# Deeper product ring, paid for by staging the start-up weights inside the broadcast-x buffer

A Trainium2 kernel in raw Bass, reviewed for correctness before it was run.

## The reference

~~~python
import numpy as np
import jax
import jax.numpy as jnp
def _softmax(x, axis=-1):
    return jax.nn.softmax(x, axis=axis)
def _gelu(x):
    return jax.nn.gelu(x, approximate=True)
def _silu(x):
    return jax.nn.silu(x)
def _sigmoid(x):
    return jax.nn.sigmoid(x)
def _layernorm(x, axis=-1, eps=1e-05):
    m = jnp.mean(x, axis=axis, keepdims=True)
    v = jnp.var(x, axis=axis, keepdims=True)
    return (x - m) / jnp.sqrt(v + eps)
def _scatter_add(tgt, idx, src, axis=0):
    return tgt.at[idx].add(src)
def _segment_sum(src, seg, n):
    return jax.ops.segment_sum(src, seg, n)
kernel_name = 'mk_rec_standalone_d1_rec_r8_418a83'
def setup_inputs(seed: int=0):
    np.random.seed(seed)
    _w = jnp.asarray
    def _rec_inputs():
        import jax
        import jax.numpy as jnp
        _rk = jax.random.key(seed)
        r_x = 8.71811e-05 + 1.00005 * jax.random.normal(jax.random.fold_in(_rk, 1), (2048, 39, 16), jnp.float32)
        return r_x
    r_x = _rec_inputs()
    def _L0_rec_setup():
        import jax, jax.numpy as jnp
        import numpy as np
        B, F, D = (1024, 39, 16)
        HIDDEN = [128, 128, 128]
        def _cin(x, Ws, bs):
            F0 = x.shape[1]
            h = x
            outs = []
            n = len(Ws)
            for i, (W, b) in enumerate(zip(Ws, bs)):
                L = W.shape[-1]
                Fk = h.shape[1]
                Wr = W.reshape(F0, Fk, L)
                z = jnp.einsum('bfd,bgd->bfgd', x, h)
                cur = jax.nn.relu(jnp.einsum('bfgd,fgl->bld', z, Wr) + b[None, :, None])
                if i != n - 1:
                    h = cur[:, :L // 2]
                    direct = cur[:, L // 2:]
                else:
                    direct = cur
                outs.append(direct)
            return jnp.concatenate(outs, axis=1).sum(-1)
        key = jax.random.key(seed)
        ks = jax.random.split(key, 8)
        x = jax.random.normal(ks[0], (B, F, D), dtype=jnp.float32)
        field_nums = [F]
        Ws, bs = ([], [])
        for i, L in enumerate(HIDDEN):
            fan_in = field_nums[0] * field_nums[-1]
            lim = np.sqrt(6.0 / fan_in)
            Ws.append(jax.random.uniform(ks[1 + i], (fan_in, L), jnp.float32, -lim, lim))
            bs.append(jnp.zeros((L,), jnp.float32))
            field_nums.append(L // 2)
        return {'x': x, 'W0': Ws[0], 'W1': Ws[1], 'W2': Ws[2], 'b0': bs[0], 'b1': bs[1], 'b2': bs[2]}
    _L0_rec_all = _L0_rec_setup()
    _L0_rec_in = {k: v for k, v in _L0_rec_all.items() if k in ('W0', 'W1', 'W2', 'b0', 'b1', 'b2')}
    del _L0_rec_all
    return {'r_x': r_x, 'L0_rec_W0': _L0_rec_in['W0'], 'L0_rec_W1': _L0_rec_in['W1'], 'L0_rec_W2': _L0_rec_in['W2'], 'L0_rec_b0': _L0_rec_in['b0'], 'L0_rec_b1': _L0_rec_in['b1'], 'L0_rec_b2': _L0_rec_in['b2']}
def reference(r_x, L0_rec_W0, L0_rec_W1, L0_rec_W2, L0_rec_b0, L0_rec_b1, L0_rec_b2):
    import jax
    import jax.numpy as jnp
    def _L0_rec_ref(x, W0, W1, W2, b0, b1, b2):
        import jax, jax.numpy as jnp
        import numpy as np
        B, F, D = (1024, 39, 16)
        HIDDEN = [128, 128, 128]
        def _cin(x, Ws, bs):
            F0 = x.shape[1]
            h = x
            outs = []
            n = len(Ws)
            for i, (W, b) in enumerate(zip(Ws, bs)):
                L = W.shape[-1]
                Fk = h.shape[1]
                Wr = W.reshape(F0, Fk, L)
                z = jnp.einsum('bfd,bgd->bfgd', x, h)
                cur = jax.nn.relu(jnp.einsum('bfgd,fgl->bld', z, Wr) + b[None, :, None])
                if i != n - 1:
                    h = cur[:, :L // 2]
                    direct = cur[:, L // 2:]
                else:
                    direct = cur
                outs.append(direct)
            return jnp.concatenate(outs, axis=1).sum(-1)
        return _cin(x, [W0, W1, W2], [b0, b1, b2])
    y = _L0_rec_ref(r_x, L0_rec_W0, L0_rec_W1, L0_rec_W2, L0_rec_b0, L0_rec_b1, L0_rec_b2)
    return y
_drawn_inputs = setup_inputs
def setup_inputs(seed=0):
    import zlib
    import numpy as np
    out = dict(_drawn_inputs(seed))
    spreads = {'L0_rec_b0': (0.0, 0.1), 'L0_rec_b1': (0.0, 0.1), 'L0_rec_b2': (0.0, 0.1)}
    factors = {}
    for name, (base, spread) in spreads.items():
        noise = np.random.default_rng([zlib.crc32(name.encode()), seed]).standard_normal(out[name].shape)
        drawn = base * np.exp(spread * noise) if base else spread * noise
        out[name] = jnp.asarray(drawn.astype(out[name].dtype))
    for name, factor in factors.items():
        out[name] = (out[name] * factor).astype(out[name].dtype)
    return out
~~~

## The kernel before

This version passed the check below.

~~~python
import concourse.bass as bass
from concourse import mybir
from contextlib import ExitStack
F = 39
D = 16
B = 2048
L = 128
H = L // 2
NCOL = 512
BB = NCOL // D
NBLK = B // BB
KS = 3
P0 = KS * F
T0 = 7
K0_LAST = (20 - KS * (T0 - 1)) * F
T1 = (F + 1) // 2
XP = 64 + F
G0, G1 = 4, T1 // 2
SLOTS = list(range(2 * G1 + G0))
S_L0, S_L2 = G1, G1 + G0
LAST_SLOTS = [s for s in SLOTS if not S_L0 <= s < S_L2]
FIRST_SLOTS = [s for s in SLOTS if S_L0 <= s < S_L2]
RING = 4
SUB_DVE = [2, 4, 6, 8, 11, 16, 18, 20, 22]
SUB_POOL = [1, 3, 5, 7, 9, 12, 13, 15, 17, 19, 21, 23]
SPLIT = sorted(SUB_DVE + SUB_POOL)
NBC = G0 + G1
BC_AFTER = [4, 5, 6, 7] + [12 + j for j in range(G1)]
SUB_LAG = 2
ACT_EVAC_AT = [[], [], [], [], [], [], [], [0], [], [], [], [], [], [], [],
               [4], [5], [6], [7], [8], [9], [10], [11], [12, 13]]
ACT_RELU_L2_AT, ACT_X_AT, ACT_RELU_L1_AT, ACT_RELU_L0_AT = 3, 9, 13, 17
DVE_SUM_L2_AT, DVE_SUM_L1_AT = 6, 18
POOL_X_AT = 11
def executed(slots, c, s):
    first = len([p for p in slots if p in FIRST_SLOTS])
    upto = len([p for p in slots if p <= s])
    if isinstance(c, int) and c == -1:
        return len([p for p in slots if p in FIRST_SLOTS and p <= s])
    skipped = first if isinstance(c, int) and c == NBLK - 1 and s >= S_L2 else 0
    return c * len(slots) + (first + upto - skipped)
def place(s, last):
    return (len(FIRST_SLOTS) + s - (G0 if last and s >= S_L2 else 0)) % RING
def tiles_of(s):
    if s < S_L0:
        return [2 * s, 2 * s + 1]
    if s < S_L2:
        g = s - S_L0
        return [0] if g == 0 else [2 * g - 1, 2 * g]
    return [2 * (s - S_L2), 2 * (s - S_L2) + 1]
def build(nc, x_t, w0a_d, w0b_d, w1_d, w2_d, eye_d, b0_d, b1_d, b2_d, y_d):
    fp32 = mybir.dt.float32
    f32r = mybir.dt.float32r
    ALU = mybir.AluOpType
    ACT = mybir.ActivationFunctionType
    AX = mybir.AxisListType
    with ExitStack() as ctx:
        def sb(name, shape, dt=fp32):
            return ctx.enter_context(nc.sbuf_tensor(name, shape, dt))
        def sem(name):
            return ctx.enter_context(nc.semaphore(name))
        w_f = [sb("w0_f", [P0, T0, L]), sb("w1_f", [128, T1, L]), sb("w2_f", [128, T1, L])]
        w_h = [sb("w0_h", [P0, T0, L], f32r), sb("w1_h", [128, T1, L], f32r), sb("w2_h", [128, T1, L], f32r)]
        w_l = [sb("w0_l", [P0, T0, L], f32r), sb("w1_l", [128, T1, L], f32r), sb("w2_l", [128, T1, L], f32r)]
        w0_mirror = sb("w0_mirror", [P0, T0, L])
        eye = sb("eye", [XP, 2 * F + 1])
        pick0 = sb("pick0", [XP, T0 + 1, P0], f32r)
        pick1 = sb("pick1", [XP, T1, 128], f32r)
        bias = sb("bias", [128, 3])
        x_in = sb("x_in", [XP, 2, NCOL])
        x_split = sb("x_split", [XP, 2, NCOL], f32r)
        x_rep = sb("x_rep", [P0, NCOL])
        x_bc = sb("x_bc", [128, T1, NCOL])
        z = sb("z", [128, RING, 2, NCOL])
        z_h = sb("z_h", [128, RING, 2, NCOL], f32r)
        z_l = sb("z_l", [128, RING, 2, NCOL], f32r)
        direct01 = sb("direct01", [128, 2, NCOL])
        direct2 = sb("direct2", [128, NCOL])
        y_sum = sb("y_sum", [128, 2, 2, BB])
        acc = [ctx.enter_context(nc.psum_tensor(f"acc{i}", [128, NCOL], fp32)) for i in range(2)]
        h = [ctx.enter_context(nc.psum_tensor(f"h{i}", [128, NCOL], fp32)) for i in range(2)]
        bc = [ctx.enter_context(nc.psum_tensor(f"bc{i}", [128, 2, NCOL], fp32)) for i in range(2)]
        w0_loaded, w12_loaded, eye_loaded, bias_loaded = (sem("w0_loaded"), sem("w12_loaded"),
                                                          sem("eye_loaded"), sem("bias_loaded"))
        x_cleared = sem("x_cleared")
        w0_summed = sem("w0_summed")
        w_high = sem("w_high")
        w_low = sem("w_low")
        picks_made = sem("picks_made")
        x_loaded = [sem("x_loaded_even"), sem("x_loaded_odd")]
        x_high = sem("x_high")
        x_low = sem("x_low")
        spread = sem("spread")
        evacuated = sem("evacuated")
        h_ready = sem("h_ready")
        acc_drained = sem("acc_drained")
        z_made = sem("z_made")
        zh_made = sem("zh_made")
        zl_dve = sem("zl_dve")
        zl_pool = sem("zl_pool")
        contracted = sem("contracted")
        summed = sem("summed")
        y_stored = [sem("y_stored_even"), sem("y_stored_odd")]
        block = ctx.enter_context(nc.Block())
        def load_x(eng, b, par, used):
            if used:
                eng.wait_ge(x_low, b - 1)
            src = x_t[:, bass.ds(b * NCOL, NCOL)]
            eng.dma_start(x_in[0:F, par, :], src).then_inc(x_loaded[par], 16)
            eng.dma_start(x_in[64:XP, par, :], src).then_inc(x_loaded[par], 16)
        def store_y(eng, c, par):
            eng.wait_ge(summed, 2 * c + 2)
            dst = y_d[:, :, bass.ds(c * BB, BB)].rearrange("a p b -> p a b")
            eng.dma_start(dst, y_sum[:, par, :, :]).then_inc(y_stored[par], 16)
        @block.sync
        def _(sp):
            sp.dma_start(eye[:, :], eye_d).then_inc(eye_loaded, 16)
            sp.wait_ge(x_cleared, 1)
            load_x(sp, 0, 0, False)
            load_x(sp, 1, 1, False)
            sp.dma_start(w_f[1][:, :, :], w1_d).then_inc(w12_loaded, 16)
            sp.wait_ge(w12_loaded, 16)
            sp.dma_start(w_f[2][:, :, :], w2_d).then_inc(w12_loaded, 16)
            def pair(c, last=False):
                for par in range(2):
                    if not last:
                        load_x(sp, c + par + 2, par, True)
                    store_y(sp, c + par, par)
            with sp.Fori(0, NBLK // 2 - 1) as i:
                pair(2 * i)
            pair(NBLK - 2, last=True)
            sp.wait_ge(y_stored[0], 16 * (NBLK // 2))
            sp.wait_ge(y_stored[1], 16 * (NBLK // 2))
        def pe_spread(pe, k, c, par, free):
            if k == 0:
                pe.wait_ge(x_low, c + 2)
            if free == "loop":
                if k < 2:
                    pe.wait_ge(evacuated, (c + 1) * (G1 + 1) - 1 + k)
                if k == 2:
                    pe.wait_ge(evacuated, (c + 1) * (G1 + 1) + 1)
            if k in (2, 3, 4, 5):
                pe.wait_ge(z_made, executed(SLOTS, c, S_L0 + k - 2))
            if free == "first" and k == 2:
                pe.wait_ge(evacuated, 1)
            if k >= 6:
                pe.wait_ge(evacuated, (c + 1) * (G1 + 1) + 1 + k - 5)
            xs = x_split[:, par, :]
            out = bc[k % 2]
            if k == 0:
                for a in range(2):
                    last = nc.tensor.matmul(out[0:P0, a, :], pick0[:, a, :], xs, start=True, stop=True)
            elif k < G0:
                for a, t in enumerate(tiles_of(S_L0 + k)):
                    last = nc.tensor.matmul(out[0:P0, a, :], pick0[:, 1 + t, :], xs, start=True, stop=True)
            else:
                for a, t in enumerate(tiles_of(k - G0)):
                    last = nc.tensor.matmul(out[:, a, :], pick1[:, t, :], xs, start=True, stop=True)
            last.then_inc(spread, 1)
        def pe_contract(pe, c, par, s, last):
            layer = 1 if s < S_L0 else 0 if s < S_L2 else 2
            stage = 3 * c + (1 if layer == 1 else 2 if layer == 0 or last else 3)
            a = acc[(par + (1 if layer == 1 else 0 if layer == 0 or last else 1)) % 2]
            tiles = tiles_of(s)
            n_tiles = T0 if layer == 0 else T1
            if tiles[0] == 0 and not (isinstance(stage, int) and stage < 2):
                pe.wait_ge(acc_drained, stage - 1)
            slot = place(s, last)
            kp = [K0_LAST if layer == 0 and t == T0 - 1 else P0 if layer == 0 else 128 for t in tiles]
            if s not in SPLIT:
                pe.wait_ge(z_made, executed(SLOTS, c, s))
                for j, t in enumerate(tiles):
                    m = nc.tensor.matmul(a[:, :], w_f[layer][0:kp[j], t, :], z[0:kp[j], slot, j, :],
                                         start=(t == 0), stop=(t == n_tiles - 1))
            else:
                pe.wait_ge(zh_made, executed(SPLIT, c, s))
                for j, t in enumerate(tiles):
                    for w in (w_h, w_l):
                        m = nc.tensor.matmul(a[:, :], w[layer][0:kp[j], t, :], z_h[0:kp[j], slot, j, :],
                                             start=(t == 0 and w is w_h), stop=False)
                if s in SUB_DVE:
                    pe.wait_ge(zl_dve, executed(SUB_DVE, c, s))
                else:
                    pe.wait_ge(zl_pool, executed(SUB_POOL, c, s))
                for j, t in enumerate(tiles):
                    m = nc.tensor.matmul(a[:, :], w_h[layer][0:kp[j], t, :], z_l[0:kp[j], slot, j, :],
                                         start=False, stop=(t == n_tiles - 1))
            m.then_inc(contracted, 1)
        @block.tensor
        def _(pe):
            pe.wait_ge(picks_made, 2)
            for k in range(G0):
                pe_spread(pe, k, -1, 0, "first")
            pe.wait_ge(w_high, 1)
            pe.wait_ge(w_low, 1)
            for s in FIRST_SLOTS:
                pe_contract(pe, -1, 1, s, False)
            pe.wait_ge(picks_made, 3)
            for k in range(G0, NBC):
                pe_spread(pe, k, -1, 0, "first")
            def pair(c, free="loop", last=False):
                for par in range(2):
                    end = last and par == 1
                    for s in (LAST_SLOTS if end else SLOTS):
                        if free == "first" and par == 0 and s in (0, S_L2):
                            pe.wait_ge(w_high, 2 if s == 0 else 3)
                            pe.wait_ge(w_low, 2 if s == 0 else 3)
                        pe_contract(pe, c + par, par, s, end)
                        for k in range(NBC):
                            if BC_AFTER[k] == s and not end:
                                pe_spread(pe, k, c + par, (par + 1) % 2, "loop")
            pair(0, free="first")
            with pe.Fori(1, NBLK // 2 - 1) as i:
                pair(2 * i)
            pair(NBLK - 2, last=True)
        def act_split_x(act, b, par, used):
            act.wait_ge(x_loaded[par], 32 * ((b - par) // 2 + 1) if isinstance(b, int) else used)
            nc.scalar.activation(x_split[:, par, :], x_in[:, par, :], ACT.Copy).then_inc(x_high, 1)
        def act_evac(act, c, k):
            act.wait_ge(spread, (c + 1) * NBC + k + 1)
            if k == 0:
                nc.scalar.activation(x_rep[:, :], bc[0][0:P0, 0, :], ACT.Copy).then_inc(evacuated, 1)
            else:
                g = k - G0
                if not (isinstance(c, int) and c == -1):
                    act.wait_ge(z_made, executed(SLOTS, c, S_L2 + g))
                nc.scalar.activation(x_bc[:, 2 * g:2 * g + 2, :], bc[k % 2][:, :, :], ACT.Copy).then_inc(evacuated, 1)
        def act_round(act, c, s, last):
            if s not in SPLIT:
                return
            act.wait_ge(z_made, executed(SLOTS, c, s))
            slot, n = place(s, last), len(tiles_of(s))
            p = P0 if S_L0 <= s < S_L2 else 128
            nc.scalar.activation(z_h[0:p, slot, 0:n, :], z[0:p, slot, 0:n, :], ACT.Copy).then_inc(zh_made, 1)
        def act_relu(act, c, par, layer, last):
            stage = {1: 1, 0: 2, 2: 2 if last else 3}[layer]
            a = acc[(par + stage) % 2]
            end = {1: S_L0 - 1, 0: S_L2 - 1, 2: SLOTS[-1]}[layer]
            act.wait_ge(contracted, executed(SLOTS, c, end))
            blk = (par + 1) % 2 if layer == 0 else par
            if layer < 2:
                for half in range(2):
                    nc.scalar.activation(h[layer][H * half:H * half + H, :], a[0:H, :], ACT.Relu,
                                         bias=bias[0:H, layer:layer + 1]).then_inc(h_ready, 1)
                dst = direct01[H:L, blk, :] if layer == 0 else direct01[0:H, blk, :]
                b = c + 1 if layer == 0 else c
                if not (isinstance(b, int) and b < 2):
                    act.wait_ge(summed, 2 * b - 3)
                nc.scalar.activation(dst, a[H:L, :], ACT.Relu, bias=bias[H:L, layer:layer + 1]).then_inc(acc_drained, 1)
            else:
                if not (isinstance(c, int) and c == 0):
                    act.wait_ge(summed, 2 * c)
                nc.scalar.activation(direct2[:, :], a[:, :], ACT.Relu, bias=bias[:, 2:3]).then_inc(acc_drained, 1)
        @block.scalar
        def _(act):
            act.dma_start(w_f[0][:, :, :], w0a_d).then_inc(w0_loaded, 16)
            act.dma_start(w0_mirror[:, :, :], w0b_d).then_inc(w0_loaded, 16)
            for n, b_d in enumerate((b0_d, b1_d, b2_d)):
                act.dma_start(bias[:, n:n + 1], b_d.rearrange("(p a) -> p a", a=1)).then_inc(bias_loaded, 16)
            act.wait_ge(eye_loaded, 16)
            nc.scalar.activation(pick0[:, 0, :].rearrange("p (k f) -> p k f", f=F),
                                 eye[:, 0:F].unsqueeze(1).to_broadcast([XP, KS, F]), ACT.Copy).then_inc(picks_made, 1)
            nc.scalar.activation(pick0[:, 1:T0 + 1, :].rearrange("p t (k f) -> p (t k) f", f=F),
                                 bass.AP(tensor=eye, offset=0, ap=[[2 * F + 1, XP], [1, T0 * KS], [1, F]]),
                                 ACT.Copy).then_inc(picks_made, 1)
            act_split_x(act, 0, 0, None)
            act.wait_ge(w0_summed, 1)
            nc.scalar.activation(w_h[0][:, :, :], w_f[0][:, :, :], ACT.Copy).then_inc(w_high, 1)
            act_evac(act, -1, 0)
            for s in FIRST_SLOTS:
                act_round(act, -1, s, False)
            act_split_x(act, 1, 1, None)
            act.wait_ge(w12_loaded, 16)
            nc.scalar.activation(w_h[1][:, :, :], w_f[1][:, :, :], ACT.Copy).then_inc(w_high, 1)
            act.wait_ge(bias_loaded, 48)
            act_relu(act, -1, 1, 0, False)
            for k in range(G0, NBC):
                act_evac(act, -1, k)
            act.wait_ge(w12_loaded, 32)
            nc.scalar.activation(w_h[2][:, :, :], w_f[2][:, :, :], ACT.Copy).then_inc(w_high, 1)
            def pair(c, first=False, last=False):
                for par in range(2):
                    end = last and par == 1
                    for s in (LAST_SLOTS if end else SLOTS):
                        act_round(act, c + par, s, end)
                        if s == ACT_RELU_L2_AT and not (first and par == 0):
                            act_relu(act, c + par - 1, (par + 1) % 2, 2, False)
                        if s == ACT_X_AT and not last:
                            act_split_x(act, c + par + 2, par, 16 * c + 64)
                        if s == (S_L0 - 1 if end else ACT_RELU_L1_AT):
                            act_relu(act, c + par, par, 1, end)
                        if s == ACT_RELU_L0_AT and not end:
                            act_relu(act, c + par, par, 0, False)
                        for k in ACT_EVAC_AT[s]:
                            if not end:
                                act_evac(act, c + par, k)
            pair(0, first=True)
            with act.Fori(1, NBLK // 2 - 1) as i:
                pair(2 * i)
            pair(NBLK - 2, last=True)
            act_relu(act, NBLK - 1, 1, 2, True)
        def dve_product(dve, c, s, last):
            slot = place(s, last)
            count = executed(SLOTS, c, s)
            if not (isinstance(count, int) and count <= RING):
                dve.wait_ge(contracted, count - RING)
            if s < S_L0 or s >= S_L2:
                layer = 1 if s < S_L0 else 2
                t = tiles_of(s)[0]
                if layer == 1:
                    dve.wait_ge(evacuated, (c + 1) * (G1 + 1) + 1 - (G1 + 1) + s + 1)
                if t == 0:
                    dve.wait_ge(h_ready, 4 * c + 2 if layer == 1 else 4 * c + 4)
                nc.vector.tensor_tensor(z[:, slot, :, :], x_bc[:, t:t + 2, :],
                                        h[layer - 1][:, :].unsqueeze(1).to_broadcast([128, 2, NCOL]),
                                        ALU.mult).then_inc(z_made, 1)
            else:
                k = s - S_L0
                dve.wait_ge(spread, (c + 1) * NBC + k + 1)
                if k == 0:
                    dve.wait_ge(evacuated, (c + 1) * (G1 + 1) + 1)
                    nc.vector.tensor_tensor(z[0:P0, slot, 0, :], bc[0][0:P0, 1, :], x_rep[:, :],
                                            ALU.mult).then_inc(z_made, 1)
                else:
                    nc.vector.tensor_tensor(z[0:P0, slot, :, :], bc[k % 2][0:P0, :, :],
                                            x_rep[:, :].unsqueeze(1).to_broadcast([P0, 2, NCOL]),
                                            ALU.mult).then_inc(z_made, 1)
        def low_part(eng, engine, done, mine, c, s, last):
            if s not in mine:
                return
            eng.wait_ge(zh_made, executed(SPLIT, c, s))
            slot, n = place(s, last), len(tiles_of(s))
            p = P0 if S_L0 <= s < S_L2 else 128
            engine.tensor_tensor(z_l[0:p, slot, 0:n, :], z[0:p, slot, 0:n, :], z_h[0:p, slot, 0:n, :],
                                 ALU.subtract).then_inc(done, 1)
        def dve_sum(dve, c, par, which, last):
            if which == 0:
                dve.wait_ge(acc_drained, 3 * c + 2)
                if not (isinstance(c, int) and c < 2):
                    dve.wait_ge(y_stored[par], 8 * c - 8 * par)
                src = direct01[:, par, :]
            else:
                dve.wait_ge(acc_drained, 3 * c + (3 if last else 4))
                src = direct2[:, :]
            nc.vector.tensor_reduce(y_sum[:, par, which, :], src.rearrange("p (b d) -> p b d", d=D),
                                    AX.X, ALU.add).then_inc(summed, 1)
        @block.vector
        def _(dve):
            nc.vector.memset(x_in[:, :, :], 0.0).then_inc(x_cleared, 1)
            dve.wait_ge(eye_loaded, 16)
            dve.wait_ge(picks_made, 2)
            nc.vector.tensor_copy(pick1[:, :, :].rearrange("p t (f g) -> p (t f) g", g=H),
                                  eye[:, F:2 * F + 1].unsqueeze(2).to_broadcast([XP, F + 1, H])).then_inc(picks_made, 1)
            dve.wait_ge(w0_loaded, 32)
            nc.vector.tensor_tensor(w_f[0][:, :, :], w_f[0][:, :, :], w0_mirror[:, :, :],
                                    ALU.add).then_inc(w0_summed, 1)
            dve.wait_ge(w_high, 1)
            nc.vector.tensor_tensor(w_l[0][:, :, :], w_f[0][:, :, :], w_h[0][:, :, :],
                                    ALU.subtract).then_inc(w_low, 1)
            for s in FIRST_SLOTS:
                dve_product(dve, -1, s, False)
            for s in FIRST_SLOTS:
                low_part(dve, nc.vector, zl_dve, SUB_DVE, -1, s, False)
            for layer in (1, 2):
                dve.wait_ge(w_high, layer + 1)
                nc.vector.tensor_tensor(w_l[layer][:, :, :], w_f[layer][:, :, :], w_h[layer][:, :, :],
                                        ALU.subtract).then_inc(w_low, 1)
            def pair(c, first=False, last=False):
                for par in range(2):
                    end = last and par == 1
                    slots = LAST_SLOTS if end else SLOTS
                    for n, s in enumerate(slots):
                        if end and s == S_L2:
                            for before in slots[n - SUB_LAG:n]:
                                low_part(dve, nc.vector, zl_dve, SUB_DVE, c + par, before, end)
                        dve_product(dve, c + par, s, end)
                        if end and G1 <= n < G1 + SUB_LAG:
                            pass
                        elif n >= SUB_LAG:
                            low_part(dve, nc.vector, zl_dve, SUB_DVE, c + par, slots[n - SUB_LAG], end)
                        elif not (first and par == 0):
                            low_part(dve, nc.vector, zl_dve, SUB_DVE, c + par - 1, SLOTS[n - SUB_LAG], False)
                        if s == DVE_SUM_L2_AT and not (first and par == 0):
                            dve_sum(dve, c + par - 1, (par + 1) % 2, 1, False)
                        if s == DVE_SUM_L1_AT:
                            dve_sum(dve, c + par, par, 0, end)
            pair(0, first=True)
            with dve.Fori(1, NBLK // 2 - 1) as i:
                pair(2 * i)
            pair(NBLK - 2, last=True)
            for s in LAST_SLOTS[-SUB_LAG:]:
                low_part(dve, nc.vector, zl_dve, SUB_DVE, NBLK - 1, s, True)
            dve_sum(dve, NBLK - 1, 1, 1, True)
        def pool_split_x(pool, b, par, before):
            if before is not None:
                pool.wait_ge(zl_pool, before)
            pool.wait_ge(x_high, b + 1)
            nc.gpsimd.tensor_tensor(x_split[64:XP, par, :], x_in[64:XP, par, :], x_split[64:XP, par, :],
                                    ALU.subtract).then_inc(x_low, 1)
            pool.wait_ge(x_low, b + 1)
        @block.gpsimd
        def _(pool):
            pool_split_x(pool, 0, 0, None)
            for s in FIRST_SLOTS:
                low_part(pool, nc.gpsimd, zl_pool, SUB_POOL, -1, s, False)
            pool_split_x(pool, 1, 1, executed(SUB_POOL, -1, S_L2 - 1))
            def pair(c, last=False):
                for par in range(2):
                    end = last and par == 1
                    for s in (LAST_SLOTS if end else SLOTS):
                        low_part(pool, nc.gpsimd, zl_pool, SUB_POOL, c + par, s, end)
                        if s == POOL_X_AT and not last:
                            pool_split_x(pool, c + par + 2, par, executed(SUB_POOL, c + par, s))
            with pool.Fori(0, NBLK // 2 - 1) as i:
                pair(2 * i)
            pair(NBLK - 2, last=True)
def kernel(**inputs):
    import numpy as _np
    import concourse.bacc as _bacc
    from concourse import mybir as _mybir
    from concourse.bass_utils import run_bass_kernel_spmd as _run
    x = _np.asarray(inputs["r_x"])
    x_t = _np.ascontiguousarray(x.transpose(1, 0, 2).reshape(F, B * D))
    w0 = _np.asarray(inputs["L0_rec_W0"]).reshape(F, F, L)
    w0a = _np.zeros((P0, T0, L), w0.dtype)
    w0b = _np.zeros((P0, T0, L), w0.dtype)
    f = _np.arange(F)
    for k in range(20):
        g, t, j = (f + k) % F, k // KS, k % KS
        w0a[j * F:(j + 1) * F, t] = w0[f, g]
        if k:
            w0b[j * F:(j + 1) * F, t] = w0[g, f]
    arrays = {"x_t": x_t, "w0a": w0a, "w0b": w0b}
    for name in ("W1", "W2"):
        w = _np.asarray(inputs["L0_rec_" + name])
        padded = _np.zeros((T1 * 128, L), w.dtype)
        padded[:F * H] = w
        arrays[name] = _np.ascontiguousarray(padded.reshape(T1, 128, L).transpose(1, 0, 2))
    eye = _np.zeros((XP, 2 * F + 1), _np.float32)
    for at in (0, 64):
        eye[at + f, f] = 1
        eye[at + f, F + f] = 1
    arrays["eye"] = eye
    for name in ("b0", "b1", "b2"):
        arrays[name] = _np.ascontiguousarray(inputs["L0_rec_" + name])
    nc = _bacc.Bacc("TRN2", target_bir_lowering=False, num_devices=1)
    args = [nc.dram_tensor("in_" + n, a.shape, _mybir.dt.from_np(a.dtype), kind="ExternalInput").ap()
            for n, a in arrays.items()]
    y_d = nc.dram_tensor("out_y", (2, 128, B), _mybir.dt.float32, kind="ExternalOutput").ap()
    build(nc, *args, y_d)
    r = _run(nc, [{"in_" + n: a for n, a in arrays.items()}], core_ids=[0])
    y = r.results[0]["out_y"]
    rows = _np.concatenate([y[0, H:L], y[0, 0:H], y[1]], axis=0)
    return _np.ascontiguousarray(rows.T)
~~~

## The change

The ring of product tiles (`z`, `z_h`, `z_l`) grows from four places to six, so the vector engine can run further ahead of the tensor engine. To make room, full-precision copies of W1 and W2 are no longer kept. Only the tiles multiplied unsplit stay resident in `w12_f`, while the full W1, W2 and the mirrored W0 are loaded into the upper tiles of `x_bc` during start-up. W1 and W2 are split there into `w_h` and `w_l`, and the mirrored W0 is added into `w0_f`, after which the first broadcast of x takes the space over.

~~~diff
--- before.py
+++ after.py
@@ -19,12 +19,13 @@
 SLOTS = list(range(2 * G1 + G0))
 S_L0, S_L2 = G1, G1 + G0
 LAST_SLOTS = [s for s in SLOTS if not S_L0 <= s < S_L2]
 FIRST_SLOTS = [s for s in SLOTS if S_L0 <= s < S_L2]
-RING = 4
+RING = 6
 SUB_DVE = [2, 4, 6, 8, 11, 16, 18, 20, 22]
 SUB_POOL = [1, 3, 5, 7, 9, 12, 13, 15, 17, 19, 21, 23]
 SPLIT = sorted(SUB_DVE + SUB_POOL)
+WHOLE = [s for s in SLOTS if s not in SPLIT and not S_L0 <= s < S_L2]
 NBC = G0 + G1
 BC_AFTER = [4, 5, 6, 7] + [12 + j for j in range(G1)]
 SUB_LAG = 2
 ACT_EVAC_AT = [[], [], [], [], [], [], [], [0], [], [], [], [], [], [], [],
@@ -58,20 +59,26 @@
         def sb(name, shape, dt=fp32):
             return ctx.enter_context(nc.sbuf_tensor(name, shape, dt))
         def sem(name):
             return ctx.enter_context(nc.semaphore(name))
-        w_f = [sb("w0_f", [P0, T0, L]), sb("w1_f", [128, T1, L]), sb("w2_f", [128, T1, L])]
+        w0_f = sb("w0_f", [P0, T0, L])
+        w12_f = sb("w12_f", [128, len(WHOLE), 2, L])
         w_h = [sb("w0_h", [P0, T0, L], f32r), sb("w1_h", [128, T1, L], f32r), sb("w2_h", [128, T1, L], f32r)]
         w_l = [sb("w0_l", [P0, T0, L], f32r), sb("w1_l", [128, T1, L], f32r), sb("w2_l", [128, T1, L], f32r)]
-        w0_mirror = sb("w0_mirror", [P0, T0, L])
         eye = sb("eye", [XP, 2 * F + 1])
         pick0 = sb("pick0", [XP, T0 + 1, P0], f32r)
         pick1 = sb("pick1", [XP, T1, 128], f32r)
         bias = sb("bias", [128, 3])
         x_in = sb("x_in", [XP, 2, NCOL])
         x_split = sb("x_split", [XP, 2, NCOL], f32r)
         x_rep = sb("x_rep", [P0, NCOL])
         x_bc = sb("x_bc", [128, T1, NCOL])
+        stage = x_bc[:, :, :].rearrange("p t n -> p (t n)")
+        at0, at1, at2 = (T1 - 12) * NCOL, (T1 - 10) * NCOL, (T1 - 5) * NCOL
+        w0_mirror = stage[0:P0, at0:at0 + T0 * L].rearrange("p (t l) -> p t l", l=L)
+        w_full = [w0_f[:, :, :],
+                  stage[:, at1:at1 + T1 * L].rearrange("p (t l) -> p t l", l=L),
+                  stage[:, at2:at2 + T1 * L].rearrange("p (t l) -> p t l", l=L)]
         z = sb("z", [128, RING, 2, NCOL])
         z_h = sb("z_h", [128, RING, 2, NCOL], f32r)
         z_l = sb("z_l", [128, RING, 2, NCOL], f32r)
         direct01 = sb("direct01", [128, 2, NCOL])
@@ -79,10 +86,10 @@
         y_sum = sb("y_sum", [128, 2, 2, BB])
         acc = [ctx.enter_context(nc.psum_tensor(f"acc{i}", [128, NCOL], fp32)) for i in range(2)]
         h = [ctx.enter_context(nc.psum_tensor(f"h{i}", [128, NCOL], fp32)) for i in range(2)]
         bc = [ctx.enter_context(nc.psum_tensor(f"bc{i}", [128, 2, NCOL], fp32)) for i in range(2)]
-        w0_loaded, w12_loaded, eye_loaded, bias_loaded = (sem("w0_loaded"), sem("w12_loaded"),
-                                                          sem("eye_loaded"), sem("bias_loaded"))
+        w0_loaded, w1_loaded, w2_loaded = sem("w0_loaded"), sem("w1_loaded"), sem("w2_loaded")
+        w12_whole_loaded, eye_loaded, bias_loaded = sem("w12_whole_loaded"), sem("eye_loaded"), sem("bias_loaded")
         x_cleared = sem("x_cleared")
         w0_summed = sem("w0_summed")
         w_high = sem("w_high")
         w_low = sem("w_low")
@@ -117,11 +124,13 @@
             sp.dma_start(eye[:, :], eye_d).then_inc(eye_loaded, 16)
             sp.wait_ge(x_cleared, 1)
             load_x(sp, 0, 0, False)
             load_x(sp, 1, 1, False)
-            sp.dma_start(w_f[1][:, :, :], w1_d).then_inc(w12_loaded, 16)
-            sp.wait_ge(w12_loaded, 16)
-            sp.dma_start(w_f[2][:, :, :], w2_d).then_inc(w12_loaded, 16)
+            sp.dma_start(w_full[1], w1_d).then_inc(w1_loaded, 16)
+            for n, s in enumerate(WHOLE):
+                w_d, t = (w1_d if s < S_L0 else w2_d), tiles_of(s)[0]
+                sp.dma_start(w12_f[:, n, :, :], w_d[:, t:t + 2, :]).then_inc(w12_whole_loaded, 16)
+            sp.dma_start(w_full[2], w2_d).then_inc(w2_loaded, 16)
             def pair(c, last=False):
                 for par in range(2):
                     if not last:
                         load_x(sp, c + par + 2, par, True)
@@ -169,9 +178,10 @@
             kp = [K0_LAST if layer == 0 and t == T0 - 1 else P0 if layer == 0 else 128 for t in tiles]
             if s not in SPLIT:
                 pe.wait_ge(z_made, executed(SLOTS, c, s))
                 for j, t in enumerate(tiles):
-                    m = nc.tensor.matmul(a[:, :], w_f[layer][0:kp[j], t, :], z[0:kp[j], slot, j, :],
+                    w = w0_f[0:kp[j], t, :] if layer == 0 else w12_f[:, WHOLE.index(s), j, :]
+                    m = nc.tensor.matmul(a[:, :], w, z[0:kp[j], slot, j, :],
                                          start=(t == 0), stop=(t == n_tiles - 1))
             else:
                 pe.wait_ge(zh_made, executed(SPLIT, c, s))
                 for j, t in enumerate(tiles):
@@ -201,8 +211,10 @@
             def pair(c, free="loop", last=False):
                 for par in range(2):
                     end = last and par == 1
                     for s in (LAST_SLOTS if end else SLOTS):
+                        if free == "first" and par == 0 and s == 0:
+                            pe.wait_ge(w12_whole_loaded, 16 * len(WHOLE))
                         if free == "first" and par == 0 and s in (0, S_L2):
                             pe.wait_ge(w_high, 2 if s == 0 else 3)
                             pe.wait_ge(w_low, 2 if s == 0 else 3)
                         pe_contract(pe, c + par, par, s, end)
@@ -223,8 +235,10 @@
             else:
                 g = k - G0
                 if not (isinstance(c, int) and c == -1):
                     act.wait_ge(z_made, executed(SLOTS, c, S_L2 + g))
+                elif g == T1 // 2 - 6:
+                    act.wait_ge(w_low, 3)
                 nc.scalar.activation(x_bc[:, 2 * g:2 * g + 2, :], bc[k % 2][:, :, :], ACT.Copy).then_inc(evacuated, 1)
         def act_round(act, c, s, last):
             if s not in SPLIT:
                 return
@@ -252,10 +266,10 @@
                     act.wait_ge(summed, 2 * c)
                 nc.scalar.activation(direct2[:, :], a[:, :], ACT.Relu, bias=bias[:, 2:3]).then_inc(acc_drained, 1)
         @block.scalar
         def _(act):
-            act.dma_start(w_f[0][:, :, :], w0a_d).then_inc(w0_loaded, 16)
-            act.dma_start(w0_mirror[:, :, :], w0b_d).then_inc(w0_loaded, 16)
+            act.dma_start(w0_f[:, :, :], w0a_d).then_inc(w0_loaded, 16)
+            act.dma_start(w0_mirror, w0b_d).then_inc(w0_loaded, 16)
             for n, b_d in enumerate((b0_d, b1_d, b2_d)):
                 act.dma_start(bias[:, n:n + 1], b_d.rearrange("(p a) -> p a", a=1)).then_inc(bias_loaded, 16)
             act.wait_ge(eye_loaded, 16)
             nc.scalar.activation(pick0[:, 0, :].rearrange("p (k f) -> p k f", f=F),
@@ -264,21 +278,21 @@
                                  bass.AP(tensor=eye, offset=0, ap=[[2 * F + 1, XP], [1, T0 * KS], [1, F]]),
                                  ACT.Copy).then_inc(picks_made, 1)
             act_split_x(act, 0, 0, None)
             act.wait_ge(w0_summed, 1)
-            nc.scalar.activation(w_h[0][:, :, :], w_f[0][:, :, :], ACT.Copy).then_inc(w_high, 1)
+            nc.scalar.activation(w_h[0][:, :, :], w_full[0], ACT.Copy).then_inc(w_high, 1)
             act_evac(act, -1, 0)
             for s in FIRST_SLOTS:
                 act_round(act, -1, s, False)
             act_split_x(act, 1, 1, None)
-            act.wait_ge(w12_loaded, 16)
-            nc.scalar.activation(w_h[1][:, :, :], w_f[1][:, :, :], ACT.Copy).then_inc(w_high, 1)
+            act.wait_ge(w1_loaded, 16)
+            nc.scalar.activation(w_h[1][:, :, :], w_full[1], ACT.Copy).then_inc(w_high, 1)
+            act.wait_ge(w2_loaded, 16)
+            nc.scalar.activation(w_h[2][:, :, :], w_full[2], ACT.Copy).then_inc(w_high, 1)
             act.wait_ge(bias_loaded, 48)
             act_relu(act, -1, 1, 0, False)
             for k in range(G0, NBC):
                 act_evac(act, -1, k)
-            act.wait_ge(w12_loaded, 32)
-            nc.scalar.activation(w_h[2][:, :, :], w_f[2][:, :, :], ACT.Copy).then_inc(w_high, 1)
             def pair(c, first=False, last=False):
                 for par in range(2):
                     end = last and par == 1
                     for s in (LAST_SLOTS if end else SLOTS):
@@ -351,20 +365,20 @@
             dve.wait_ge(picks_made, 2)
             nc.vector.tensor_copy(pick1[:, :, :].rearrange("p t (f g) -> p (t f) g", g=H),
                                   eye[:, F:2 * F + 1].unsqueeze(2).to_broadcast([XP, F + 1, H])).then_inc(picks_made, 1)
             dve.wait_ge(w0_loaded, 32)
-            nc.vector.tensor_tensor(w_f[0][:, :, :], w_f[0][:, :, :], w0_mirror[:, :, :],
+            nc.vector.tensor_tensor(w0_f[:, :, :], w0_f[:, :, :], w0_mirror,
                                     ALU.add).then_inc(w0_summed, 1)
             dve.wait_ge(w_high, 1)
-            nc.vector.tensor_tensor(w_l[0][:, :, :], w_f[0][:, :, :], w_h[0][:, :, :],
+            nc.vector.tensor_tensor(w_l[0][:, :, :], w0_f[:, :, :], w_h[0][:, :, :],
                                     ALU.subtract).then_inc(w_low, 1)
             for s in FIRST_SLOTS:
                 dve_product(dve, -1, s, False)
             for s in FIRST_SLOTS:
                 low_part(dve, nc.vector, zl_dve, SUB_DVE, -1, s, False)
             for layer in (1, 2):
                 dve.wait_ge(w_high, layer + 1)
-                nc.vector.tensor_tensor(w_l[layer][:, :, :], w_f[layer][:, :, :], w_h[layer][:, :, :],
+                nc.vector.tensor_tensor(w_l[layer][:, :, :], w_full[layer], w_h[layer][:, :, :],
                                         ALU.subtract).then_inc(w_low, 1)
             def pair(c, first=False, last=False):
                 for par in range(2):
                     end = last and par == 1
~~~

## The check

The check is the build for the chip, then a run in the instruction-level simulator with its race detector on. The run must end, and the outputs must be finite and agree with the reference within bounds. The ways it can end:

A. it passes
B. a data race: two accesses to the same memory (SBUF, PSUM or DRAM) that nothing orders, a PSUM bank conflict among them
C. a semaphore race: a wait that different increments can meet, or an increment or clear that is not ordered with a wait and can change what the wait sees
D. deadlock or hang: instructions wait on each other for ever, whether the build finds the cycle, the simulator stops, or the run times out
E. NaN or inf turns up in an output or on the way
F. wrong values: finite, but they differ from the reference by more than the check allows
G. a read of memory that was never written or still holds another tile's data, or an access out of bounds
H. the build refuses the kernel: no space, an operand or instruction that the hardware rules do not allow, or a check of the builder such as low-precision accumulation
I. the chip stops the program with an error

## The review, before the run

**Staging in `x_bc` (highest risk).**
- The flat row has 10240 words. `w0_mirror` takes 4096..4992 (tiles 8–9), `w_full[1]` 5120..7680 (tiles 10–14) and `w_full[2]` 7680..10240 (tiles 15–19). They do not overlap.
- Evacuation g writes tiles 2g and 2g+1, so g=0..3 touch only tiles 0–7. The first dangerous one is g=4, and `elif g == T1 // 2 - 6` gives exactly 4. It is reached because c is the integer -1.
- `act.wait_ge(w_low, 3)` follows the vector engine's last read of `w_full[2]`, and in that engine's order its reads of `w_full[1]` and `w0_mirror`.
- ScalarE's own reads precede `w_high` 2 and 3, which VectorE awaits before `w_low` 2 and 3.
- The DMA writes are closed by `w0_loaded` 32, `w1_loaded` 16 and `w2_loaded` 16, each awaited before the first read.

**Start-up deadlock.**
- `w_low` 3 needs `w_high` 3. ScalarE now raises that before any evacuation with k≥4.
- `w_high` 3 needs only `w2_loaded`, and SP issues that load with no wait after `x_cleared`.
- VectorE's first four products and its slot-11 low part need spreads 0–3, evacuation 0 and `zh_made`. All precede the new wait.
- PE's spread k=10 waits for `evacuated` 6, which is evacuation k=8. That evacuation needs nothing later from PE. No cycle exists.

**Ring seam.**
- `place` is 2,3,4,5 for slots 10–13 of block -1, then 4 for slot 0 of block 0, so the first step is not consecutive.
- Slots 0 and 1 (counts 5 and 6) skip the `contracted` wait while reusing the places of slots 12 and 13.
- Slot 0 waits for `h_ready` 2. ScalarE raises that only after `contracted` reaches 4, so every first product has been consumed.
- Slots 4 and 5 wait for `contracted` 3 and 4, which covers slots 10 and 11 at places 2 and 3.
- Afterwards 24 slots divide by 6: slot 23 sits at 3 and the next slot 0 at 4. In the last block slot 9 is at 1 and slot 14 at 2.
- `z_h` and `z_l` inherit the order through `z_made` and `zh_made`.

**Orders that might have leaned on four places.**
- `h[0]` is rewritten after `contracted` of slot 13, and `h[1]` after slot 9. Both follow their last product reads.
- `x_bc` waits on `z_made`. `x_rep` follows a spread issued after slot 4.
- `bc` and `acc` keep explicit waits. The repeated use of `acc[1]` between blocks -1 and 0 is covered because slot 0 waits for `evacuated` 2, which follows the relu.
- `direct01`, `direct2` and `y_sum` keep their `summed`, `acc_drained` and `y_stored` counts.

**Resident weights.** `WHOLE` is [0, 14], both starting at tile 0. `w12_f[:, n, :, :]` receives tiles 0–1 of W1 and W2. PE waits for 32, the total of the two DMAs, before slot 0; that also covers slot 14. Slot 10 uses `w0_f`, final after `w0_summed`, through `w_high` 1.

**Semaphores.** Separate names replace the serialised `w12_loaded`. Every wait on a multi-DMA semaphore in the changed loads is for the full total.

**Space.** The new sum is about 199656 bytes per partition, against 197096 before. The Trainium skill's SBUF page gives about 208 KiB (212992) usable, so it fits. PSUM still uses eight banks.

**Names and shapes.** No reference to `w_f` or `w12_loaded` remains. The local `stage` and `w` shadow nothing needed later. The staged views are [117,7,128] and [128,20,128], matching their DMAs and splits.

**Numerics.** The same products and the same split run in the same accumulation order. No staged word is read before it is loaded.

The place deserving least trust is the handover of `x_bc` from weights to x, guarded by one wait in `act_evac`. The numbers close it.

A 88%, B 5%, C 1%, D 2%, E 0.5%, F 1%, G 0.5%, H 2%, I 0%.
Forecast: A.

## The result

The version passed the check.

## Why

The evidence is one passing run of the version before and one of the version after. No run with a line left out is shown, so every "would" below is reasoned from the code and not run.

**Handover of `x_bc`.**
- The staged weights lie in words 4096–4992 (`w0_mirror`, tiles 8–9), 5120–7680 (`w_full[1]`, tiles 10–14) and 7680–10240 (`w_full[2]`, tiles 15–19).
- Evacuations g=0..3 write only tiles 0–7. At g=4 ScalarE meets `elif g == T1 // 2 - 6:` followed by `act.wait_ge(w_low, 3)`. That count is reached after VectorE's last read of the staged W1 and W2.
- ScalarE's own reads are ordered by the same chain: they raise `w_high` 2 and 3, and VectorE waits for these before raising `w_low` 2 and 3.
- The mirror is already free at that point, since `act.wait_ge(w0_summed, 1)` comes earlier. The wait is therefore strictly needed only from g=5, where tile 10 begins.
- With the test at g == 6, evacuation 5 would overwrite tiles 10 and 11 with nothing ordering it after VectorE's read of `w_full[1]`. That would be a race.

**Order of the splits on ScalarE.**
- The copy into `w_h[2]` was moved ahead of the loop `for k in range(G0, NBC)`.
- Had it stayed after that loop, ScalarE would stand at the `w_low` 3 wait in evacuation g=4, with the increment `w_high` 3 later in its own code. VectorE needs `w_high` 3 to raise `w_low` 3. ScalarE would wait for VectorE and VectorE for ScalarE, for ever.

**The ring.**
- `place` gives 2, 3, 4, 5 for the opening slots 10–13 and then 4 for slot 0. The counts for slots 0 and 1 are 5 and 6, so `count <= RING` skips their `contracted` wait while they reuse the places of slots 12 and 13.
- `dve.wait_ge(h_ready, ...)` with value 2 closes this. ScalarE raises it only after `contracted` 4.
- The old ring had the same kind of step: slot 0 waited only for `contracted` 1, so `h_ready` carried the order there too.
- Later trips work because 24 slots divide by 6. A ring of 5 would put slot 0 at place 4, where slot 20 of the block before sat, while its `contracted` wait would reach only slot 19.

**Loads.**
- W1 and W2 now load without a wait between them, each on its own semaphore.
- On one shared semaphore, a wait for 16 could be met by increments of both transfers. The Trainium skill's DMA page describes this.
- The pair on `w12_whole_loaded` is awaited at its full total, 32.

**Space.** The tensors add up to 199656 bytes per partition. A ring of six without the staging would need 221672, more than the roughly 208 KiB usable.

The runs do not show whether the deeper ring saves time, nor which waits are the only cover for their pair.

## On a chip

Nothing shown ran on a chip, so the speed of the deeper ring and the chip's own rounding of the high parts into float32r remain open. The ordering of the staged weights rests on completion semaphores in the code, which is the form of ordering that the Trainium skill's DMA and VectorE pages ask for.

## The review in hindsight

The forecast of A was right. The deciding step was working the handover in words and tiles: "The first dangerous one is g=4, and `elif g == T1 // 2 - 6` gives exactly 4." The review then followed `w_low` 3 back through `w_high` 3 to a load that waits for nothing later, and checked what VectorE needs before that point; together these ruled out the race and the deadlock.

The second useful step was not trusting the ring's `contracted` wait at the seam. The review saw that slots 0 and 1 skip it and found the cover in `h_ready` 2.

It could have added that the mirror was already free through `w0_summed`, so the guard stands one evacuation earlier than needed. Its line that `w_high` 3 needs only `w2_loaded` names the nearest wait: in ScalarE's order that increment also follows `w0_summed`, evacuation 0, the second x split and `w1_loaded`, among others. Neither point alters the result.

## What to carry to other kernels

When a buffer is lent to start-up data, work out in elements which later write first reaches each staged piece, and check that a wait ahead of that write follows the last read on every engine. Then check that the increments behind that wait do not stand later in the waiting engine's own program. When a ring changes depth, recompute the places at the prologue seam, at the loop's back edge and in the shortened last trip, because a wait of the form count minus depth names the last user of the place only where places have followed one another for the whole depth of the ring, and at any other step the cover has to be looked for. Loads that no longer wait for each other need a semaphore each, or a wait for the full total.
